# A change to a kernel

A Trainium2 kernel in raw Bass. Each change is traced through the code before it is run; then its result is given, and at the end why.

## The inputs

From the reference program:

~~~python
kernel_name = 'mk_decoder_postln_d1_seqx_r8_80e7e4'
~~~

The reference program's inputs, by name, type and shape:

~~~text
x: float32 [4, 256, 512]
ctx_4096: float32 [4, 1601, 512]
L0_attn_w_qkv: float32 [512, 6144]
L0_attn_w_o: float32 [4096, 512]
L0_xattn_Wq: float32 [1536, 512]
L0_xattn_Wk: float32 [384, 512]
L0_xattn_Wv: float32 [384, 512]
L0_xattn_Wo: float32 [512, 1536]
L0_ffn_lora_A: float32 [8, 16, 512]
L0_ffn_lora_B: float32 [8, 512, 16]
L0_ffn_W: float32 [512, 512]
L0_ffn_bias: float32 [512]
L0_ffn_lora_weights: float32 [8]
~~~

## The kernel

This version passes the check below. Parts that the changes do not touch are left out, as marked.

~~~python
from contextlib import ExitStack
import concourse.bass as bass
import numpy as np
from concourse import mybir
F32 = mybir.dt.float32
F32R = mybir.dt.float32r
ALU = mybir.AluOpType
ACT = mybir.ActivationFunctionType
X = mybir.AxisListType.X
P = 128
BANK = 512
HI, LO = 0, 1
PARTS = ((HI, HI), (HI, LO), (LO, HI))
NEG = -1e30
B, T, D = 4, 256, 512
TOK = B * T
C = D // P
TILES = TOK // P
EPS = 1e-5
KVH, GRP, HD = 8, 4, 128
NHALF, HALF = 2, 512
SCALE_A = HD ** -0.5
FEAT_A = (GRP + 2) * HD
CTX, KV2, G2, HD2 = 1601, 4, 4, 96
# ... lines 25 to 29 left out
NT2 = len(KT2)
CHUNKS2 = [(0, 512), (512, 512), (1024, 512), (1536, S2 - 1536)]
ROWB = HD2
def f(ap):
    return ap.bitcast(F32)
class Sem:
    def __init__(self, nc, stack, name, per=0, start=0):
        self.sem, self.per, self.start = stack.enter_context(nc.semaphore(name)), per, start
    def at(self, g, k):
        return g * self.per + (k + self.start)
TILE_V, TILE_K = GRP + 1, GRP
ROPED = (TILE_K, *range(GRP))
UNITS = 2 * B
HEADS = B * GRP
# ... lines 44 to 137 left out
RING = 5
READS = {"vtr": "proj", "vt": "proj", "vhi": "proj", "vlo": "proj", "swap": "proj", "cos": "proj", "add": "wo",
         "mhi": "mt", "mlo": "mt", "q": "mq"}
FT = 12
# ... lines 142 to 145 left out
CHUNKS = [(i * CH, CH) for i in range(6)] + [(6 * CH, S2 - 6 * CH)]
# ... lines 147 to 150 left out
def ring_places(orders, start=0):
    ringed = [x for x in steps(orders, "pe") if x[0][0] in RINGED]
    return {x: start + i for i, x in enumerate(ringed)}
def self_attention(nc, x_t, x_rows, w_qkv, w_o, cos_t, sin_t, mask, eye, idr, acc, w, raw, wq, wk, wv, ctx_t, wraw, w_kv,
# ... lines 155 to 163 left out
    with ExitStack() as st:
        def sb(name, shape, dt=F32):
            return st.enter_context(nc.sbuf_tensor(name, shape, dt))
        def sem(name, per=0, start=0):
            return Sem(nc, st, name, per, start)
# ... lines 169 to 189 left out
        pr = sb("a_pr", [P, 2, 2, 2, 3 * P], F32R)
# ... lines 191 to 205 left out
        ps_s = st.enter_context(nc.psum_tensor("a_s", [P, BANK], F32))
        ps_t = st.enter_context(nc.psum_tensor("a_t", [P, BANK], F32))
        ps_y = st.enter_context(nc.psum_tensor("a_y_ps", [P, BANK], F32))
# ... lines 209 to 214 left out
        w_hi, w_lo = sem("a_w_hi", C), sem("a_w_lo", C)
# ... lines 216 to 224 left out
        s_made, mx_made = sem("a_s_made", HEADS), sem("a_mx_made", 2 * HEADS, 3)
        crossed = sem("a_crossed", HEADS)
        exp_done, recips, scaled = sem("a_exp_done", HEADS, 2), sem("a_recips", HEADS), sem("a_scaled", 2 * HEADS)
        t_made, p_hi, p_lo = sem("a_t_made", HEADS, 4), sem("a_p_hi", HEADS), sem("a_p_lo", HEADS, 1)
        pv_done, y_hi, y_lo = sem("a_pv_done", UNITS, 2), sem("a_y_hi", UNITS), sem("a_y_lo", UNITS, 1)
# ... lines 230 to 234 left out
        kv_in, h_in, kv_hi, kv_lo, h_hi = (sem(f"a_{k}") for k in ("kv_in", "h_in", "kv_hi", "kv_lo", "h_hi"))
# ... lines 236 to 324 left out
        def _(pe):
# ... lines 326 to 389 left out
            def values(u, g):
                b = u // 2
                pe.wait_ge(v_lo.sem, v_lo.at(g, b // 2 + 1))
                pe.wait_ge(p_lo.sem, p_lo.at(g, 2 * u + 2))
                pe.wait_ge(y_lo.sem, y_lo.at(g, u))
                out = ps_y[:].rearrange("p (h q) -> p h q", h=2)
                for kt in range(2):
                    for i, (a, m) in enumerate(PARTS):
                        mm = pe.matmul(out[:, :, kt * P:T], v[:, b // 2, a, 2 * (b % 2) + kt, :],
                                       pr[:, u % 2, m, :, kt * T:T + kt * P], start=kt == 0 and i == 0,
                                       stop=kt == 1 and i == 2, skip_group_check=True)
                mm.then_inc(pv_done.sem, 1)
# ... lines 402 to 414 left out
            def turn_rows(t, bank):
                pe.wait_ge(x1_done.sem, t + 1)
                for c in range(C):
                    mm = pe.transpose(bank[:, c * P:(c + 1) * P], acc[:, t, c * P:(c + 1) * P], f(idr[:]))
                mm.then_inc(full.sem, 1)
            def queries(step, bank):
# ... lines 421 to 426 left out
                for c in range(C):
                    for a, m in PARTS:
                        mm = pe.matmul(bank[:], wq_s[:, a, c, ft * P:(ft + 1) * P], xt[:, m, c, n * HALF:(n + 1) * HALF],
# ... lines 430 to 459 left out
        def _(act):
# ... lines 461 to 463 left out
            def handle(step, g0, ahead, k, first):
# ... lines 465 to 471 left out
                elif kind == "split_w":
                    c = arg[0]
                    src, s, value = raw_slot(g, c, first)
# ... lines 475 to 478 left out
                elif kind == "split_wo":
                    h = arg[0]
                    src, s, value = raw_slot(g, C + h, first)
# ... lines 482 to 710 left out
SIDE = P // 2
REST = HD2 - SIDE
KX, KL, KD, KE = range(4)
QH, QL, QD, QS = range(4)
TERMS = ((KX, QH, SIDE), (KX, QL, SIDE), (KL, QH, SIDE), (KD, QD, SIDE), (KE, QS, REST + 1))
PASSES = KV2
STEPS = PASSES * NT2
# ... lines 718 to 723 stand in the diff
    for j in range(last):
# ... lines 725 to 727 left out
        s += [("v", j, t) for t in TILES_OF_CHUNK[j]]
# ... lines 729 to 738 stand in the diff
        s += [("max", 0, i) for i in behind.get(x, [])]
# ... lines 740 to 771 stand in the diff
            s += [wo.pop(0)]
        if last and p == 3 and j >= 3:
            s += [y.pop(0)]
        if last and (p, j) == (3, 2):
# ... lines 776 to 782 stand in the diff
        body = attention_steps(b + 1 == B)
        if b + 1 == B:
# ... lines 785 to 791 stand in the diff
    return s
def cross_attention(nc, idr, edges, ctx_t, w_kv, hraw, hid_mem, hid, xt_dram, q_dram, q_out, y_dram, y_out, last_loads,
                    w_mem, woraw, y_first, wt, la, lb, lora_w, bias, x1_dram, out_dram):
    ALPHA_OVER_RANK = 2.0
    proj = projections()
    NP = len(proj)
    NCH = len(CHUNKS)
    w_k, w_v = w_kv[:, :, 0], w_kv[:, :, 1]
    with ExitStack() as st:
        def sb(name, shape, dt=F32):
            return st.enter_context(nc.sbuf_tensor(name, shape, dt))
        def sem(name, per=0, start=0):
            return Sem(nc, st, name, per, start)
        v_mem = nc.sbuf_base
        v = sb("b_v", [P, KV2, 2, NT2, HD2 + 1], F32R)
        kx_mem = nc.sbuf_base
        kx = sb("b_kx", [P, KV2 // 2, 4, S2], F32R)
        q_mem = nc.sbuf_base
        q = sb("b_q", [P, 2, 4, BANK], F32R)
# ... lines 811 to 817 stand in the diff
        sb("b_hid", [P, 2 * 2 * C * CHMAX])
        pf_mem = nc.sbuf_base
        pf = sb("b_pf", [P, 2, 2 * BANK])
        pr_mem = nc.sbuf_base
        pr = sb("b_pr", [P, 2, 2, 2 * BANK], F32R)
        mx = sb("b_mx", [P, 2, 2, 4, len(BLOCKS)])
# ... lines 824 to 843 left out
        ws = over(ws_mem, "c_ws", [P, 2, C, D], F32R)
# ... lines 845 to 848 left out
        lw = sb("c_lw", [P, 1])
# ... lines 850 to 874 stand in the diff
                 "f_full z_done stat_done mean_done eps_done std_done rstd_done normed biased").split()
        (lw_in, bias_in, lb_done, w_full, w_sum, w_hi, w_lo, wo_hi, wo_lo, y_in, y_hi, y_lo, y_full, turned, t_hi,
# ... lines 877 to 880 left out
        END = B - 1
# ... lines 882 to 887 left out
        nth = {x: i for i, x in enumerate(norms)}
        blk = st.enter_context(nc.Block())
        def from_context(j):
            c0, n = CHUNKS[j]
            return min(n, CTXP - c0)
# ... lines 893 to 908 stand in the diff
        def slot(kv):
            return (kv + 2) % KV2
        def spare(arg):
            return arg[-1] == "spare"
        def high_part(act, b, k):
# ... lines 914 to 926 stand in the diff
            if j >= 2:
                act.wait_ge(full.sem, full.at(b, max(k for k, p in enumerate(proj) if p[1] == j - 2) + 1))
            act.activation(hid[:, j % 2, HI, :, 0:n], hraw[:, :, 0:n], ACT.Copy).then_inc(h_hi.sem, 1)
        @blk.sync
        def _(sp):
            def load_chunk(b, j, low_done):
                c0, n = CHUNKS[j]
                own = from_context(j)
                for c in range(C):
                    if low_done is not None:
                        sp.wait_ge(h_lo.sem, low_done + c - (C - 1))
                    sp.dma_start(hraw[:, c, 0:own], ctx_t[b, :, c, c0:c0 + own]).then_inc(h_in.sem, 16)
                if own < n:
                    sp.wait_ge(full.sem, full.at(b, max(k for k, p in enumerate(proj) if p[1] == j - 2) + 1))
                    for c in range(C):
                        sp.dma_start(f(hid[:, j % 2, :, c, own:n]), xt_dram[:, :, c, b * T:(b + 1) * T]).then_inc(text_in[c].sem, 16)
            def load_queries(b, p):
                pair, hp = divmod(p, 2)
                for s in range(2):
                    at = ((2 * pair + s) * G2 + 2 * hp) * HD2
                    src = q_dram[at:at + 2 * HD2, b * T:(b + 1) * T].rearrange("(h d) t -> d h t", h=2)
                    own, again = rest(s)
                    for dst, rows in ((qraw[side(s), 0, :], src[0:SIDE]), (qraw[own, 1, :], src[SIDE:HD2]),
                                      (qraw[again, 1, :], src[SIDE:HD2])):
                        sp.dma_start(dst.rearrange("d (h t) -> d h t", h=2), rows).then_inc(q_in.sem, 16)
# ... lines 952 to 958 stand in the diff
                        sp.dma_start(f(dst), f(src)).then_inc(first_q_in.sem, 16)
            def first_keys(b, block):
                c0, n = BLOCKS[block]
                for s in range(2):
# ... lines 963 to 968 stand in the diff
                sp.dma_start(y_later[:], y_dram[:, b * T:(b + 1) * T].rearrange("(k p) t -> p k t", p=P)).then_inc(y_in, 16)
# ... lines 970 to 972 left out
            for s in range(2):
                at = s * SIDE + REST
                sp.dma_start(f(kx[at:at + 1, :, KE, :]), edges[:, 0:KV2 // 2 * S2].rearrange("o (h s) -> o h s", h=KV2 // 2))\
                  .then_inc(edges_in.sem, 16)
            load_queries(0, 0)
            def handle(step, b):
                kind, *arg = step
                if kind == "hidden":
                    j = arg[0]
                    if j + 1 < NCH:
# ... lines 983 to 991 stand in the diff
                        load_queries(b + 1, 0)
                    else:
                        sp.dma_start(bias_s[:], bias.to_broadcast([P, D])).then_inc(bias_in, 16)
                elif kind == "proj":
                    what, j, i = proj[arg[0]]
                    if (what, i) == ("k", KTILES - 1) and (j % 2 or j == NCH - 1):
                        if j == 1:
                            first_queries(b)
# ... lines 1000 to 1009 stand in the diff
                        sp.wait_ge(s.sem, s.at(1, 0))
                    for dst, src in last_loads:
                        sp.dma_start(dst, src).then_inc(late_in.sem, 16)
                    sp.dma_start(lw[:], lora_w).then_inc(lw_in, 16)
                elif kind == "spread":
                    n = arg[0]
                    p, s = divmod(n, 2)
                    pair, hp = divmod(p, 2)
                    at = ((2 * pair + s) * G2 + 2 * hp) * HD2
                    sp.wait_ge(y_made.sem, y_made.at(b, n + 1))
                    sp.dma_start(y_dram[at:at + 2 * HD2, b * T:(b + 1) * T].rearrange("(h d) t -> d h t", h=2),
                                 y[:, n % 2, :].rearrange("d (h t) -> d h t", h=2)).then_inc(y_out[n % 2].sem, 16)
                elif kind == "split" and b == END:
                    sp.wait_ge(s_made.sem, s_made.at(b, STEPS))
# ... lines 1024 to 1038 left out
        def _(pe):
            def project(k, b):
                kind, j, i = proj[k]
                c0, n = CHUNKS[j]
                if (kind, i) == ("k", 0):
                    pe.wait_ge(h_hi.sem, h_hi.at(b, j + 1))
                if k >= 4:
                    pe.wait_ge(kv_lo.sem, kv_lo.at(b, k - 3))
# ... lines 1047 to 1054 stand in the diff
                        pe.wait_ge(h_lo.sem, h_lo.at(b, j * C + c + 1))
                        if j == NCH - 1:
                            pe.wait_ge(text_in[c].sem, text_in[c].at(b, 16))
                    if (k, c) == (NP - 1, C - 1):
                        shift_row(0, b)
                    for a, m in PARTS:
                        if kind == "k":
                            mm = pe.matmul(bank[:, 0:n], w_k[:, a, c, i * P:(i + 1) * P],
                                           hid[:, j % 2, m, c, 0:n], start=s == 0, stop=s == 3 * C - 1)
                        else:
                            t0, rows = KT2[i]
                            mm = pe.matmul(bank[0:rows, 0:KV2 * HD2], hid[:, j % 2, a, c, t0 - c0:t0 - c0 + rows],
                                           w_v[:, m, c, :], start=s == 0, stop=s == 3 * C - 1)
                        s += 1
                mm.then_inc(full.sem, 1)
# ... lines 1070 to 1094 stand in the diff
                                           kx[side(s), pair, kc, c0:c0 + n], start=kc == KX, stop=kc == KD)
                mm.then_inc(m_full.sem, 1)
            def shift_row(p, b):
                pe.wait_ge(neg_made.sem, neg_made.at(b, p + 1))
                if p == 0:
                    for i in range(8):
                        mm = pe.transpose(ps_m[0:1, i * P:(i + 1) * P].bitcast(F32R), neg[:, 0, i:i + 1], idr[:])
                else:
                    for i in range(8):
                        for r in range(2):
                            at = r * BANK + i * SIDE
                            mm = pe.transpose(ps_m[0:1, at:at + SIDE].bitcast(F32R), neg[side(r), p % 2, i:i + 1],
                                              idr[side(r), side(r)])
                mm.then_inc(row_full.sem, 1)
            def scores(k, b):
                p, t = divmod(k, NT2)
                t0, rows = KT2[t]
# ... lines 1112 to 1122 stand in the diff
                        at = slice(s * SIDE, s * SIDE + deep)
# ... lines 1124 to 1146 stand in the diff
                if t >= 2:
                    pe.wait_ge(z_done, nth[(t - 2, 0)] + 1)
                else:
                    pe.wait_ge(mx_made.sem, mx_made.at(END, UNITS2 * PASSES))
# ... lines 1151 to 1153 left out
                for k in range(FT):
# ... lines 1155 to 1160 left out
                    for i, (a, m) in enumerate(PARTS):
                        mm = pe.matmul(ps_y[t % 2], y_c[b % 2][:, k, a, (t % 2) * P:(t % 2 + 1) * P], wo_s[:, k, m, :],
                                       start=k == 0 and i == 0, stop=k == FT - 1 and i == 2)
                mm.then_inc(y_full, 1)
            def turn(t):
                pe.wait_ge(normed, nth[(t, 0)] + 1)
# ... lines 1167 to 1174 stand in the diff
            def feed(t):
                pe.wait_ge(t_hi, t + 1)
                pe.wait_ge(t_lo, t + 1)
                pe.wait_ge(w_lo, C)
# ... lines 1179 to 1181 left out
                for c in range(C):
                    for a, m in PARTS:
                        mm = pe.matmul(fed(t), x2t[t % 2][:, a, c * P:(c + 1) * P], ws[:, m, c, :], start=i == 0,
                                       stop=i == 3 * C - 1)
                        i += 1
                mm.then_inc(f_full, 1)
            def adapters(c0):
                if c0 == 0:
                    pe.wait_ge(lb_done, 1)
                    pe.wait_ge(exp_done.sem, exp_done.at(END, STEPS))
# ... lines 1192 to 1210 left out
            feed(TILES - 1)
        @blk.scalar
# ... lines 1213 to 1219 stand in the diff
                act.wait_ge(full.sem, full.at(b, k + 1))
                if what == "v":
                    rows = KT2[i][1]
                    act.activation(v[0:rows, :, HI, i, 0:HD2],
                                   bank_of(k)[0:rows, 0:KV2 * HD2].rearrange("p (h d) -> p h d", h=KV2), ACT.Copy)\
                       .then_inc(kv_hi.sem, 1)
                elif i < KTILES - 1:
                    act.activation(kx[:, i, KX, c0:c0 + n], bank_of(k)[:, 0:n], ACT.Copy).then_inc(kv_hi.sem, 1)
# ... lines 1228 to 1232 left out
            def handle(step, b):
# ... lines 1234 to 1236 left out
                elif kind == "proj":
                    if arg[0] < NP - 1:
                        project_high(arg[0], b)
# ... lines 1240 to 1252 stand in the diff
                        project_high(NP - 1, b)
                elif kind == "scores":
                    k = arg[0]
                    if k:
                        high_part(act, b, k - 1)
# ... lines 1258 to 1263 stand in the diff
                    if b == END:
                        for c in range(C):
                            act.wait_ge(w_sum, c + 1)
                            act.activation(ws[:, HI, c, :], wt[:, c, :], ACT.Copy).then_inc(w_hi, 1)
# ... lines 1268 to 1282 stand in the diff
                    n = arg[0]
                    act.wait_ge(recs_made.sem, recs_made.at(b, n + 1))
                    for i in range(32, HD2, 32):
                        s = act.activation(recs[i:i + 32, :], recs[0:32, :], ACT.Copy)
                    s.then_inc(spread.sem, 1)
            run(act, handle)
            def split_y(b, k0, n):
# ... lines 1290 to 1292 left out
                act.activation(y_c[b % 2][:, k0:k0 + n, HI, :], y_later[:, k0:k0 + n, :], ACT.Copy).then_inc(y_hi, n)
            def turned_high(t):
# ... lines 1295 to 1297 left out
                act.activation(x2t[t % 2][:, HI, :], ps_t, ACT.Copy).then_inc(t_hi, 1)
# ... lines 1299 to 1308 left out
        @blk.vector
# ... lines 1310 to 1316 stand in the diff
            dve.memset(f(v[:, :, LO, 0:tail, HD2]), 0.0).then_inc(const_made.sem, 1)
            dve.memset(f(v[:, :, :, tail, :]), 0.0).then_inc(zero_made.sem, 1)
            dve.wait_ge(zero_made.sem, 1)
            dve.memset(f(v[0:SIDE, :, HI, tail, HD2]), 1.0).then_inc(const_made.sem, 1)
            dve.memset(f(v[SIDE:KT2[tail][1], :, HI, tail, HD2]), 1.0).then_inc(const_made.sem, 1)
            def project_low(k, b):
                what, j, i = proj[k]
                c0, n = CHUNKS[j]
                dve.wait_ge(kv_hi.sem, kv_hi.at(b, k + 1))
                if what == "v":
                    rows = KT2[i][1]
                    dve.tensor_tensor(v[0:rows, :, LO, i, 0:HD2],
                                      bank_of(k)[0:rows, 0:KV2 * HD2].rearrange("p (h d) -> p h d", h=KV2),
                                      f(v[0:rows, :, HI, i, 0:HD2]), ALU.subtract).then_inc(kv_lo.sem, 1)
                elif i < KTILES - 1:
                    dve.tensor_tensor(kx[:, i, KL, c0:c0 + n], bank_of(k)[:, 0:n], f(kx[:, i, KX, c0:c0 + n]), ALU.subtract)\
                       .then_inc(kv_lo.sem, 1)
                else:
# ... lines 1335 to 1338 left out
                    s.then_inc(kv_lo.sem, 1)
            def handle(step, b):
                kind, *arg = step
                if kind == "proj":
                    if arg[0] < NP - 2:
                        project_low(arg[0], b)
                elif kind == "max":
                    p, i = arg
# ... lines 1347 to 1353 stand in the diff
                        dve.reduce_max(neg[:, p % 2, :], mx[:, p % 2].rearrange("p s t k -> p (s t) k"), X, negate=True)\
                           .then_inc(neg_made.sem, 1)
                        if p == 0:
                            project_low(NP - 2, b)
# ... lines 1358 to 1360 left out
                    dve.tensor_scalar(lb, lb, lw[:, 0:1], ALPHA_OVER_RANK, ALU.mult, ALU.mult).then_inc(lb_done, 1)
# ... lines 1362 to 1382 stand in the diff
                    dve.reciprocal(rec[:], recs[0:32, :].rearrange("p (b j) -> p b j", j=32)[:, :, 0]).then_inc(recips.sem, 1)
                    dve.wait_ge(recips.sem, recips.at(b, n + 1))
                    dve.transpose(recs[0:32, :], rec[:].rearrange("p (b o) -> p b o", o=1).to_broadcast([32, BANK // 32, 32]))\
# ... lines 1386 to 1388 left out
            def split_turned(t):
                dve.wait_ge(t_hi, t + 1)
                dve.tensor_tensor(x2t[t % 2][:, LO, :], ps_t, f(x2t[t % 2][:, HI, :]), ALU.subtract).then_inc(t_lo, 1)
            def add_bias(t):
                dve.wait_ge(turned, t + 1)
                dve.tensor_tensor(x2[:, t % 3, :], x2[:, t % 3, :], bias_s[:], ALU.add).then_inc(biased, 1)
            def add(i):
# ... lines 1396 to 1406 left out
            def normalise(i):
# ... lines 1408 to 1419 left out
                dve.tensor_scalar(row, row, mv[:, s, 0:1], rstd[:, s:s + 1], ALU.subtract, ALU.mult).then_inc(normed, 1)
            for i, (t, which) in enumerate(norms):
# ... lines 1422 to 1429 left out
                add(i)
# ... lines 1431 to 1434 left out
        def _(pool):
# ... lines 1436 to 1441 stand in the diff
                kind, *arg = step
                if kind == "hidden":
# ... lines 1444 to 1450 left out
                    for c in range(C):
                        pool.tensor_tensor(hid[:, j % 2, LO, c, 0:n], hraw[:, c, 0:n], f(hid[:, j % 2, HI, c, 0:n]),
                                           ALU.subtract).then_inc(h_lo.sem, 1)
                elif kind == "wo2":
                    k = arg[0]
                    pool.wait_ge(wo_hi, k + 1)
                    pool.tensor_tensor(wo_s[:, k, LO, :], woraw[:, k, :], f(wo_s[:, k, HI, :]), ALU.subtract).then_inc(wo_lo, 1)
                elif kind == "y2":
                    k = arg[0]
                    pool.wait_ge(late_in.sem, 16 * len(last_loads))
                    pool.wait_ge(wo_lo, FT)
# ... lines 1462 to 1477 stand in the diff
                    s = y_out[n % 2]
# ... lines 1479 to 1492 stand in the diff
                    pool.wait_ge(y_hi, FT * b + k + 4)
                    if k == 0:
                        pool.wait_ge(normed, nth[(2 * b - 2, 0)] + 1)
                    pool.tensor_tensor(y_c[b % 2][:, k:k + 4, LO, :], y_later[:, k:k + 4, :],
                                       f(y_c[b % 2][:, k:k + 4, HI, :]), ALU.subtract).then_inc(y_lo, 4)
def program(nc, x_t, x_rows, w_qkv, w_o, cos_t, sin_t, mask, eye, ctx_t, wq, wk, wv, wo2, w_t, lora_a, lora_bt,
            lora_w, bias, out):
    FT = H2 * HD2 // P
    x1_dram = nc.dram_tensor("x1_rows", [P, TILES, D], F32).ap()
    xt_dram = nc.dram_tensor("x1_t", [P, 2, C, TOK], F32).ap()
    q_dram = nc.dram_tensor("queries", [H2 * HD2, TOK], F32).ap()
    edges = nc.dram_tensor("edges", [1, P * EDGE], F32).ap()
    y_dram = nc.dram_tensor("attended", [H2 * HD2, TOK], F32).ap()
    with ExitStack() as outer:
        def sb(stack, name, shape, dt=F32):
            return stack.enter_context(nc.sbuf_tensor(name, shape, dt))
        def arena(stack, name, nbytes):
            base = nc.sbuf_base
            stack.enter_context(nc.sbuf_tensor(name, [P, nbytes // 4], F32))
            return base
        def at(address, name, shape, dt=F32):
            return nc.alloc_sbuf_tensor_at(name, shape, dt, offset=address)
# ... lines 1515 to 1519 left out
        with ExitStack() as st:
            acc = st.enter_context(nc.sbuf_tensor("acc", [P, TILES, D], F32, side="right"))
# ... lines 1522 to 1529 left out
        y_first, wt = at(hid_mem, "y_first", [P, FT, T]), at(hid_mem + 4 * FT * T, "wt", [P, C, D])
# ... lines 1531 to 1536 left out
def kernel(x, ctx_4096, L0_attn_w_qkv, L0_attn_w_o, L0_xattn_Wq, L0_xattn_Wk, L0_xattn_Wv, L0_xattn_Wo,
# ... lines 1538 to 1543 left out
    rows = x.reshape(TOK, D)
# ... lines 1545 to 1552 left out
    keys, queries = np.arange(T)[None, None, :], np.arange(P)[:, None, None] + P * np.arange(2)[None, :, None]
# ... lines 1554 to 1583 left out
~~~

## The check

Each version is built for the chip and then run in the instruction-level simulator with its race detector on. The run must end, and the outputs must be finite and agree with the reference within bounds. A version can fail by a data race, a semaphore race, a deadlock, NaN or inf, wrong values, a read of memory that it has not written, or a refusal by the build. The simulator fills memory that was never written with NaN and refuses most reads of bytes that still belong to an earlier tile. The race detector takes semaphore waits and drains, with what follows from them, as order. Queue order serves between TensorE's matmuls and transposes, except in the row-tile case below; on another engine it does not order a compute instruction's write after an earlier compute instruction's read, whatever the distance. It also counts as data races, when nothing orders them, two engines on one PSUM bank and 32-partition quadrant, reads included; two matmuls from different row tiles of one tiling mode into one bank and quadrant; and two Pool instructions in which different Q7 cores both read or both write the same 16 partitions, the cores being counted from each operand's start partition. A wait on an engine's compute instruction covers its earlier compute instructions. Most reads of SBUF or PSUM bytes last written under another tensor's name are refused, padding included.

## Change 1, to the kernel above

~~~diff
--- before.py
+++ after.py
@@ -718,6 +718,7 @@
 OUTS = 2 * PASSES
 BLOCKS = [(i * BANK, min(BANK, S2 - i * BANK)) for i in range(4)]
 UNITS2 = 4 * len(BLOCKS)
+LOWS = 768
 def projections():
     last = len(CHUNKS) - 1
     s = []
@@ -729,10 +730,9 @@
     return s + [("v", last, t) for t in TILES_OF_CHUNK[last]]
 def projection_steps(ahead):
     last = len(CHUNKS) - 1
-    behind = {("k", 2, 0): [0], ("k", 2, 2): [1], ("v", 2, 4): [2], ("v", 2, 5): [3],
-              ("k", 4, 0): [4], ("k", 4, 2): [5], ("v", 4, 8): [6], ("v", 4, 9): [7],
-              ("k", 6, 1): [8], ("k", 6, 2): [9, 10], ("v", 5, 10): [11],
-              ("v", 5, 11): [12], ("v", 6, 14): [13, 14], ("v", 6, 12): [15]}
+    behind = {("k", 2, 2): [0], ("v", 2, 4): [1], ("v", 2, 5): [2], ("k", 3, 0): [3],
+              ("k", 4, 2): [4], ("v", 4, 8): [5], ("v", 4, 9): [6], ("k", 5, 0): [7],
+              ("v", 5, 10): [8, 9], ("v", 5, 11): [10, 11], ("v", 6, 14): [12, 13], ("v", 6, 12): [14, 15]}
     s = []
     for k, x in enumerate(projections()):
         s += [("proj", k)]
@@ -740,32 +740,33 @@
         if x[0] == "k" and x[2] == 0 and x[1] < last and not (ahead and x[1] == 0):
             s += [("hidden", x[1] + 1)]
         if x == ("k", 0, 2) and not ahead:
-            s += [("queries", 0)]
+            s += [("queries", 0, 0), ("queries", 0, 1)]
         if x == ("k", 1, 2):
-            s += [("queries", 1)]
+            s += [("queries", 1, 0), ("queries", 1, 1)]
     return s + [("row", 0)]
 def attention_steps(last):
-    s = []
+    s, left = [], []
     twice = (3, 6, 9, 12)
     wo, y = [("wo2", k) for k in range(FT)], [("y2", k) for k in range(FT)]
     for k in range(STEPS):
         p, j = divmod(k, NT2)
-        units = []
-        if p + 1 < PASSES and 1 <= j <= 12:
-            first = j - 1 + sum(x < j for x in twice)
-            units = [("max", p + 1, i) for i in range(first, first + 1 + (j in twice))]
-        step = [("scores", k)] + units[:-1] + [("pv", k - 2)] * (k >= 2) + units[-1:]
-        s += step if j else step[::-1]
-        if j == 0 and p in (1, 2):
-            s += [("queries", p + 1)]
+        if j == 0:
+            left = [("max", p + 1, i) for i in range(UNITS2) if p + 1 < PASSES]
+        n = (2 if j < 2 else 1) if p == 0 else 0 if j == 0 else 1 + (j in twice)
+        units, left = left[:n], left[n:]
+        before, behind = [[("pv", k - 2, i)] * (k >= 2) for i in range(2)]
+        scores = [("scores", k)]
+        s += (scores + before if j == 2 else before + scores) + behind + units
+        if p in (1, 2) and j < 2:
+            s += [("queries", p + 1, j)]
         if p + 1 < PASSES and j == 13:
             s += [("row", p + 1)]
         if p and j in (4, 7):
             s += [("sums", 2 * (p - 1) + j // 7)]
         if p and j in (5, 8):
             s += [("spread", 2 * (p - 1) + j // 8)]
-        if p == 3 and j == 2:
-            s += [("queries", 0, "next")]
+        if p == 3 and j in (2, 3):
+            s += [("queries", 0, j - 2, "next")]
         if p in (1, 2) and j == 8:
             s += [("hidden", p - 1, "spare", "next")]
         if last and p == 2 and j >= 3:
@@ -776,7 +777,7 @@
             s += [("lora",)]
     return s + [("split", STEPS - 1)]
 def schedule_b():
-    tail = [("pv", STEPS - 2), ("pv", STEPS - 1)]
+    tail = [("pv", k, i) for k in (STEPS - 2, STEPS - 1) for i in range(2)]
     ends = [(what, n) for n in (OUTS - 2, OUTS - 1) for what in ("sums", "spread")]
     s = [(x, 0) for x in projection_steps(False)]
     for b in range(B):
@@ -785,7 +786,7 @@
             return s + [(x, b) for x in body + [("first_rows",)] + tail + ends if x[-1] != "next"]
         s += [(x[:-1], b + 1) if x[-1] == "next" else (x, b) for x in body]
         head = projection_steps(True)
-        s += [(x, b + 1) for x in head[:2]] + [(x, b) for x in tail]
+        s += [(x, b) for x in tail[:2]] + [(x, b + 1) for x in head[:2]] + [(x, b) for x in tail[2:]]
         for i, x in enumerate(ends):
             s += [(y, b + 1) for y in head[2 + 2 * i:4 + 2 * i]] + [(x, b)]
         s += [(x, b + 1) for x in head[2 + 2 * len(ends):]]
@@ -811,7 +812,6 @@
         qraw_mem = nc.sbuf_base
         qraw = sb("b_qraw", [P, 2, BANK])
         o = sb("b_o", [P, 2, BANK])
-        o_more = sb("b_o_more", [HD2 + 1, 2, BANK])
         y = sb("b_y", [HD2, 2, BANK])
         recs = sb("b_recs", [HD2, BANK])
         sb("b_gap", [P, (hid_mem - nc.sbuf_base) // 4])
@@ -850,25 +850,26 @@
         stats, mv = sb("c_stats", [P, 2, 6]), sb("c_mv", [P, 2, 2])
         std, rstd = sb("c_std", [P, 2]), sb("c_rstd", [P, 2])
         ps_s = st.enter_context(nc.psum_tensor("b_s", [P, 2 * BANK], F32))
-        ps_m = st.enter_context(nc.psum_tensor("b_m", [P, 2 * BANK], F32))
-        ps_o = st.enter_context(nc.psum_tensor("b_o_ps", [P, 4 * BANK], F32))
+        ps_m = st.enter_context(nc.psum_tensor("b_m", [P, 4 * BANK], F32))
+        ps_o = st.enter_context(nc.psum_tensor("b_o_ps", [P, 2 * BANK], F32))
         ps_w = [ps_s[:, i * BANK:(i + 1) * BANK] for i in range(2)]
         ps_f = [ps_o[:, i * BANK:(i + 1) * BANK] for i in range(2)]
         ps_y = [ps_m[:, i * BANK:(i + 1) * BANK] for i in range(2)]
-        ps_t = ps_o[:, 2 * BANK:3 * BANK]
+        ps_t = ps_m[:, 2 * BANK:3 * BANK]
         const_made, zero_made = sem("b_const_made"), sem("b_zero_made")
         edges_in, late_in = sem("b_edges_in"), sem("b_late_in")
         h_in, text_in = sem("b_h_in", 16 * C * NCH), [sem(f"b_text_in{c}", 16) for c in range(C)]
         h_hi, h_lo = sem("b_h_hi", NCH), sem("b_h_lo", NCH * C)
-        q_in, q_hi, q_lo = sem("b_q_in", 16 * 6 * PASSES), sem("b_q_hi", PASSES), sem("b_q_lo", PASSES)
+        q_in, q_hi, q_lo = sem("b_q_in", 16 * 6 * PASSES), sem("b_q_hi", 2 * PASSES), sem("b_q_lo", 2 * PASSES)
         full, kv_hi, kv_lo = sem("b_full", NP), sem("b_kv_hi", NP), sem("b_kv_lo", NP)
         first_q_in, first_k_in = sem("b_first_q_in", 64), [sem(f"b_first_k_in{i}", 64) for i in range(len(BLOCKS))]
-        ends_in = sem("b_ends_in", 64)
+        ends_in = [sem(f"b_ends_in{i}", 32 * (len(BLOCKS), 1)[i]) for i in range(KV2 // 2)]
         m_full, mx_made = sem("b_m_full", UNITS2 * PASSES), sem("b_mx_made", UNITS2 * PASSES, 1)
         neg_made, row_full, row_made = sem("b_neg_made", PASSES), sem("b_row_full", PASSES), sem("b_row_made", PASSES)
         s_made, exp_done = sem("b_s_made", STEPS), sem("b_exp_done", STEPS, 1)
-        p_hi, p_lo, pv_done = sem("b_p_hi", STEPS), sem("b_p_lo", STEPS, 2), sem("b_pv_done", 2 * STEPS)
-        o_low, o_high, o_sum = sem("b_o_low", OUTS, 2), sem("b_o_high", OUTS, 2), sem("b_o_sum", OUTS)
+        p_hi, pv_done = sem("b_p_hi", STEPS), sem("b_pv_done", STEPS)
+        p_lo, p_rest = sem("b_p_lo", STEPS, 2), sem("b_p_rest", STEPS, 2)
+        o_out = [sem(f"b_o_out{s}", PASSES) for s in range(2)]
         columns, recips, recs_made, spread = (sem(f"b_{k}", OUTS) for k in ("columns", "recips", "recs_made", "spread"))
         y_made = sem("b_y_made", OUTS, 2)
         names = ("lw_in bias_in lb_done w_full w_sum w_hi w_lo wo_hi wo_lo y_in y_hi y_lo y_full turned t_hi t_lo "
@@ -893,16 +894,16 @@
         def fed(t):
             return ps_f[t % 2] if t < TILES - 1 else ps_y[t % 2 - 1]
         def bank_of(k):
-            tile = (ps_s, ps_o)[k % 4 // 2]
+            tile = ps_s if k % 4 < 2 else ps_m[:, 2 * BANK:4 * BANK] if k < 4 else ps_o
             return tile[:, (k % 2) * BANK:(k % 2 + 1) * BANK]
         def side(s):
             return slice(s * SIDE, (s + 1) * SIDE)
         def rest(h):
             return slice((h % 2) * SIDE, (h % 2) * SIDE + REST), slice((h % 2) * SIDE + REST, (h % 2 + 1) * SIDE)
-        def sum_of(s, r):
-            return ps_o[0:HD2 + 1, (2 * s + r) * BANK:(2 * s + r + 1) * BANK]
-        def maxima_in(p, i):
-            return ps_o[:, 2 * BANK:4 * BANK] if p == 0 and i % 2 else ps_m
+        def sum_of(s):
+            return ps_o[0:HD2 + 1, s * BANK:(s + 1) * BANK]
+        def maxima_in(i):
+            return ps_m[:, i % 2 * 2 * BANK:(i % 2 + 1) * 2 * BANK]
         def run(e, handle):
             for step, b in schedule_b():
                 handle(step, b)
@@ -914,13 +915,13 @@
             rows = KT2[k % NT2][1]
             act.wait_ge(exp_done.sem, exp_done.at(b, k + 1))
             if k >= 2:
-                act.wait_ge(pv_done.sem, pv_done.at(b, 2 * (k - 1)))
+                act.wait_ge(pv_done.sem, pv_done.at(b, k - 1))
             act.activation(pr[0:rows, k % 2, HI, :], pf[0:rows, k % 2, :], ACT.Copy).then_inc(p_hi.sem, 1)
-        def low_part(dve, b, k):
+        def low_part(e, b, k, at, done):
             rows = KT2[k % NT2][1]
-            dve.wait_ge(p_hi.sem, p_hi.at(b, k + 1))
-            dve.tensor_tensor(pr[0:rows, k % 2, LO, :], pf[0:rows, k % 2, :], f(pr[0:rows, k % 2, HI, :]),
-                              ALU.subtract).then_inc(p_lo.sem, 1)
+            e.wait_ge(p_hi.sem, p_hi.at(b, k + 1))
+            e.tensor_tensor(pr[0:rows, k % 2, LO, at], pf[0:rows, k % 2, at], f(pr[0:rows, k % 2, HI, at]),
+                            ALU.subtract).then_inc(done.sem, 1)
         def split_hidden(act, b, j):
             n = from_context(j)
             act.wait_ge(h_in.sem, h_in.at(b, 16 * C * (j + 1)))
@@ -952,7 +953,7 @@
             def first_queries(b):
                 if b:
                     sp.wait_ge(pv_done.sem, pv_done.at(b, 0))
-                sp.wait_ge(q_hi.sem, q_hi.at(b, 1))
+                sp.wait_ge(q_hi.sem, q_hi.at(b, 2))
                 for s in range(2):
                     for dst, src in ((q_first[0:SIDE, s, :], q[side(s), 0, QH, :]),
                                      (q_first[SIDE:HD2, s, :], q[rest(s)[0], 0, QD, :])):
@@ -963,6 +964,8 @@
                     for dst, src in ((k_first[0:SIDE, s, c0:c0 + n], kx[side(s), 0, KX, c0:c0 + n]),
                                      (k_first[SIDE:HD2, s, c0:c0 + n], kx[rest(s)[0], 0, KD, c0:c0 + n])):
                         sp.dma_start(f(dst), f(src)).then_inc(first_k_in[block].sem, 16)
+                for s in range(2):
+                    sp.dma_start(f(kx[rest(s)[0], 0, KE, c0:c0 + n]), f(kx[rest(s)[0], 0, KD, c0:c0 + n])).then_inc(ends_in[0].sem, 16)
             def load_attended(b):
                 for s in y_out:
                     sp.wait_ge(s.sem, s.at(b + 1, 0))
@@ -983,9 +986,9 @@
                         load_chunk(b, j + 1, h_lo.at(b, (j + 1) * C))
                     elif b < END:
                         load_chunk(b + 1, 0, h_lo.at(b, NCH * C))
-                elif kind == "queries":
+                elif kind == "queries" and arg[1] == 1:
                     p = arg[0]
-                    sp.wait_ge(q_lo.sem, q_lo.at(b, p + 1))
+                    sp.wait_ge(q_lo.sem, q_lo.at(b, 2 * (p + 1)))
                     if p + 1 < PASSES:
                         load_queries(b, p + 1)
                     elif b < END:
@@ -1000,10 +1003,8 @@
                         sp.wait_ge(kv_hi.sem, kv_hi.at(b, arg[0] + 1))
                         first_keys(b, j // 2)
                         if j == NCH - 1:
-                            for pair in range(KV2 // 2):
-                                for s in range(2):
-                                    sp.dma_start(f(kx[rest(s)[0], pair, KE, :]), f(kx[rest(s)[0], pair, KD, :]))\
-                                      .then_inc(ends_in.sem, 16)
+                            for s in range(2):
+                                sp.dma_start(f(kx[rest(s)[0], 1, KE, :]), f(kx[rest(s)[0], 1, KD, :])).then_inc(ends_in[1].sem, 16)
                 elif kind == "scores" and arg[0] == 0 and b == END:
                     sp.wait_ge(full.sem, full.at(b, NP))
                     for s in y_out:
@@ -1047,8 +1048,9 @@
                 elif k < 2:
                     pe.wait_ge(exp_done.sem, exp_done.at(b, 0))
                 else:
-                    pe.wait_ge(o_low.sem, o_low.at(b, -1))
-                    pe.wait_ge(o_high.sem, o_high.at(b, -1))
+                    pe.wait_ge(mx_made.sem, mx_made.at(b, 0))
+                if k in (6, 7) and b:
+                    pe.wait_ge(o_out[k - 6].sem, o_out[k - 6].at(b, 0))
                 bank, s = bank_of(k), 0
                 for c in range(C):
                     if (kind, i) == ("k", 0):
@@ -1070,25 +1072,22 @@
             def coarse(p, i, b):
                 block, t = divmod(i, 4)
                 c0, n = BLOCKS[block]
-                out, at = maxima_in(p, i), slice(t * P, (t + 1) * P)
+                out, at = maxima_in(i), slice(t * P, (t + 1) * P)
+                if p == 0 and i == 0:
+                    pe.wait_ge(kv_lo.sem, kv_lo.at(b, 4))
+                pe.wait_ge(mx_made.sem, mx_made.at(b, UNITS2 * p + i - 1))
                 if p == 0:
                     if i == 0:
                         pe.wait_ge(first_q_in.sem, first_q_in.at(b, 64))
                     if t == 0:
                         pe.wait_ge(first_k_in[block].sem, first_k_in[block].at(b, 64))
-                    if i == 1:
-                        pe.wait_ge(o_low.sem, o_low.at(b, 0))
-                        pe.wait_ge(o_high.sem, o_high.at(b, 0))
-                    if i >= 2:
-                        pe.wait_ge(mx_made.sem, mx_made.at(b, i - 1))
                     for s in range(2):
                         mm = pe.matmul(out[:, s * BANK:s * BANK + n], q_first[:, s, at], k_first[:, s, c0:c0 + n],
                                        start=True, stop=True)
                 else:
                     pair = p // 2
                     if i == 0:
-                        pe.wait_ge(q_hi.sem, q_hi.at(b, p + 1))
-                    pe.wait_ge(mx_made.sem, mx_made.at(b, UNITS2 * p + i))
+                        pe.wait_ge(q_hi.sem, q_hi.at(b, 2 * (p + 1)))
                     for kc, qc in ((KX, QH), (KD, QD)):
                         for s in range(2):
                             mm = pe.matmul(out[:, s * BANK:s * BANK + n], q[side(s), p % 2, qc, at],
@@ -1112,11 +1111,12 @@
                 if k == 0:
                     if b == 0:
                         pe.wait_ge(edges_in.sem, 32)
-                    pe.wait_ge(ends_in.sem, ends_in.at(b, 64))
                     pe.wait_ge(kv_lo.sem, kv_lo.at(b, NP - 2))
                 if t == 0:
+                    if p % 2 == 0:
+                        pe.wait_ge(ends_in[p // 2].sem, ends_in[p // 2].at(b + 1, 0))
                     pe.wait_ge(row_made.sem, row_made.at(b, p + 1))
-                    pe.wait_ge(q_lo.sem, q_lo.at(b, p + 1))
+                    pe.wait_ge(q_lo.sem, q_lo.at(b, 2 * (p + 1)))
                 pe.wait_ge(exp_done.sem, exp_done.at(b, k))
                 for i, (kc, qc, deep) in enumerate(TERMS):
                     for s in range(2):
@@ -1124,23 +1124,26 @@
                         mm = pe.matmul(ps_s[0:rows, s * BANK:(s + 1) * BANK], kx[at, p // 2, kc, t0:t0 + rows],
                                        q[at, p % 2, qc, :], start=i == 0, stop=i == len(TERMS) - 1)
                 mm.then_inc(s_made.sem, 1)
-            def values(k, b):
+            def values(k, part, b):
                 p, t = divmod(k, NT2)
-                pe.wait_ge(p_hi.sem, p_hi.at(b, k + 1))
-                pe.wait_ge(p_lo.sem, p_lo.at(b, k + 1))
-                if k == 0:
-                    pe.wait_ge(kv_lo.sem, kv_lo.at(b, NP))
-                    if b == 0:
-                        pe.wait_ge(const_made.sem, 5)
-                for s in range(2):
-                    if t == 0:
-                        pe.wait_ge(o_low.sem, o_low.at(b, 2 * p + s - 1))
-                        pe.wait_ge(o_high.sem, o_high.at(b, 2 * p + s - 1))
-                    for i, (a, m) in enumerate(PARTS):
-                        for r in range(2):
-                            mm = pe.matmul(sum_of(s, r), v[side(r), slot(2 * (p // 2) + s), a, t, :],
-                                           pr[side(r), k % 2, m, s * BANK:(s + 1) * BANK],
-                                           start=t == 0 and i == 0, stop=t == NT2 - 1 and i == 2)
+                if part == 0:
+                    pe.wait_ge(p_hi.sem, p_hi.at(b, k + 1))
+                    pe.wait_ge(p_lo.sem, p_lo.at(b, k + 1))
+                    pe.wait_ge(p_rest.sem, p_rest.at(b, k + 1))
+                    if k == 0:
+                        pe.wait_ge(kv_lo.sem, kv_lo.at(b, NP))
+                        if b == 0:
+                            pe.wait_ge(const_made.sem, 5)
+                    if t == 0 and p:
+                        for s in o_out:
+                            pe.wait_ge(s.sem, s.at(b, p))
+                for i, (a, m) in enumerate(PARTS):
+                    for r in range(2):
+                        s = (r + k + part) % 2
+                        mm = pe.matmul(sum_of(s), v[side(r), slot(2 * (p // 2) + s), a, t, :],
+                                       pr[side(r), k % 2, m, s * BANK:(s + 1) * BANK],
+                                       start=t == 0 and part == 0 and i == 0, stop=t == NT2 - 1 and part == 1 and i == 2)
+                if part == 1:
                     mm.then_inc(pv_done.sem, 1)
             def output(t):
                 b = t // 2
@@ -1167,8 +1170,8 @@
                 if t:
                     pe.wait_ge(t_lo, t)
                 else:
-                    pe.wait_ge(o_low.sem, o_low.at(END, OUTS))
-                    pe.wait_ge(o_high.sem, o_high.at(END, OUTS))
+                    for s in o_out:
+                        pe.wait_ge(s.sem, s.at(END, PASSES))
                 for c in range(C):
                     mm = pe.transpose(ps_t[:, c * P:(c + 1) * P].bitcast(F32R), x2_bits[:, t % 3, c * P:(c + 1) * P], idr[:])
                 mm.then_inc(turned, 1)
@@ -1213,7 +1216,6 @@
         def _(act):
             act.sem_inc(h_hi.sem, 1)
             act.sem_inc(exp_done.sem, 1)
-            act.sem_inc(o_low.sem, 2)
             def project_high(k, b):
                 what, j, i = proj[k]
                 c0, n = CHUNKS[j]
@@ -1240,13 +1242,13 @@
                 elif kind == "row":
                     p = arg[0]
                     act.wait_ge(row_full.sem, row_full.at(b, p + 1))
-                    act.wait_ge(q_lo.sem, q_lo.at(b, p + 1))
+                    act.wait_ge(q_lo.sem, q_lo.at(b, 2 * (p + 1)))
                     for s in range(2):
                         at = s * SIDE + REST
                         dst, src = q[at:at + 1, p % 2, QS, :], ps_m[0:1, s * BANK:(s + 1) * BANK]
                         if p:
                             dst = dst.rearrange("o (t r j) -> o t r j", t=4, r=2)
-                            src = ps_m[0:1, :].rearrange("o (r k t j) -> o k t r j", r=2, k=2, t=4)[:, s]
+                            src = ps_m[0:1, 0:2 * BANK].rearrange("o (r k t j) -> o k t r j", r=2, k=2, t=4)[:, s]
                         last = act.activation(dst, src, ACT.Copy)
                     last.then_inc(row_made.sem, 1)
                     if p == 0:
@@ -1258,6 +1260,7 @@
                     rows = KT2[k % NT2][1]
                     act.wait_ge(s_made.sem, s_made.at(b, k + 1))
                     act.wait_ge(p_lo.sem, p_lo.at(b, k - 1))
+                    act.wait_ge(p_rest.sem, p_rest.at(b, k - 1))
                     act.activation(pf[0:rows, k % 2, :], ps_s[0:rows, :], ACT.Exp, scale=SCALE_B).then_inc(exp_done.sem, 1)
                 elif kind == "split":
                     high_part(act, b, arg[0])
@@ -1268,15 +1271,14 @@
                 elif kind == "wo2":
                     k = arg[0]
                     act.wait_ge(late_in.sem, 16 * len(last_loads))
-                    act.wait_ge(pv_done.sem, pv_done.at(b, 2 * 2 * NT2))
+                    act.wait_ge(pv_done.sem, pv_done.at(b, 2 * NT2))
                     act.activation(wo_s[:, k, HI, :], woraw[:, k, :], ACT.Copy).then_inc(wo_hi, 1)
-                elif kind == "pv" and arg[0] % NT2 == NT2 - 1:
+                elif kind == "pv" and arg[0] % NT2 == NT2 - 1 and arg[1] == 1:
                     k = arg[0]
-                    for s in range(2):
-                        n = 2 * (k // NT2) + s
-                        act.wait_ge(pv_done.sem, pv_done.at(b, 2 * k + s + 1))
-                        act.wait_ge(y_made.sem, y_made.at(b, n - 1))
-                        act.activation(o[0:HD2 + 1, s, :], sum_of(s, 0), ACT.Copy).then_inc(o_low.sem, 1)
+                    n = 2 * (k // NT2)
+                    act.wait_ge(pv_done.sem, pv_done.at(b, k + 1))
+                    act.wait_ge(y_made.sem, y_made.at(b, n - 1))
+                    act.activation(o[0:HD2 + 1, 0, :], sum_of(0), ACT.Copy).then_inc(o_out[0].sem, 1)
                     if (b, k) == (END, STEPS - 1):
                         act.activation(std[:, 1:2], f(idr[:, 0:1]), ACT.Sqrt)
                 elif kind == "spread":
@@ -1310,7 +1312,6 @@
         def _(dve):
             dve.sem_inc(mx_made.sem, 1)
             dve.sem_inc(p_lo.sem, 2)
-            dve.sem_inc(o_high.sem, 2)
             dve.memset(o[HD2:P, :, :], 1.0).then_inc(const_made.sem, 1)
             tail = NT2 - 1
             dve.memset(f(v[:, :, HI, 0:tail, HD2]), 1.0).then_inc(const_made.sem, 1)
@@ -1347,7 +1348,7 @@
                     block, t = divmod(i, 4)
                     n = BLOCKS[block][1]
                     dve.wait_ge(m_full.sem, m_full.at(b, UNITS2 * p + i + 1))
-                    dve.reduce_max(mx[:, p % 2, :, t, block], maxima_in(p, i).rearrange("p (s k) -> p s k", s=2)[:, :, 0:n], X)\
+                    dve.reduce_max(mx[:, p % 2, :, t, block], maxima_in(i).rearrange("p (s k) -> p s k", s=2)[:, :, 0:n], X)\
                        .then_inc(mx_made.sem, 1)
                     if i == UNITS2 - 1:
                         dve.wait_ge(mx_made.sem, mx_made.at(b, UNITS2 * (p + 1)))
@@ -1362,21 +1363,20 @@
                 elif kind == "scores" and arg[0] or kind == "split":
                     if arg[0] == 1 and kind == "scores":
                         project_low(NP - 1, b)
-                    low_part(dve, b, arg[0] - (kind == "scores"))
+                    low_part(dve, b, arg[0] - (kind == "scores"), slice(0, LOWS), p_lo)
                     if kind == "split" and b == END:
                         for c in range(C):
                             dve.wait_ge(w_full, c + 1)
                             dve.tensor_tensor(wt[:, c, :], ps_w[c % 2], wt[:, c, :], ALU.add).then_inc(w_sum, 1)
-                elif kind == "pv" and arg[0] % NT2 == NT2 - 1:
+                elif kind == "pv" and arg[0] % NT2 == NT2 - 1 and arg[1] == 1:
                     k = arg[0]
-                    for s in range(2):
-                        n = 2 * (k // NT2) + s
-                        dve.wait_ge(pv_done.sem, pv_done.at(b, 2 * k + s + 1))
-                        dve.wait_ge(y_made.sem, y_made.at(b, n - 1))
-                        dve.tensor_copy(o_more[:, s, :], sum_of(s, 1)).then_inc(o_high.sem, 1)
+                    n = 2 * (k // NT2) + 1
+                    dve.wait_ge(pv_done.sem, pv_done.at(b, k + 1))
+                    dve.wait_ge(y_made.sem, y_made.at(b, n - 1))
+                    dve.tensor_copy(o[0:HD2 + 1, 1, :], sum_of(1)).then_inc(o_out[1].sem, 1)
                 elif kind == "sums":
                     n = arg[0]
-                    dve.wait_ge(o_sum.sem, o_sum.at(b, n + 1))
+                    dve.wait_ge(o_out[n % 2].sem, o_out[n % 2].at(b, n // 2 + 1))
                     dve.wait_ge(y_made.sem, y_made.at(b, n))
                     dve.transpose(recs[0:32, :], o[HD2:P, n % 2, :]).then_inc(columns.sem, 1)
                     dve.wait_ge(columns.sem, columns.at(b, n + 1))
@@ -1436,6 +1436,7 @@
             for s in y_out:
                 pool.sem_inc(s.sem, 16)
             pool.sem_inc(y_made.sem, 2)
+            pool.sem_inc(p_rest.sem, 2)
             pool.sem_inc(h_in.sem, 16 * C)
             pool.sem_inc(h_lo.sem, C)
             def handle(step, b):
@@ -1462,16 +1463,12 @@
                     pool.tensor_copy(y_in0[:, k, HI, :], y_first[:, k, :]).then_inc(y_hi, 1)
                     pool.wait_ge(y_hi, k + 1)
                     pool.tensor_tensor(y_in0[:, k, LO, :], y_first[:, k, :], f(y_in0[:, k, HI, :]), ALU.subtract).then_inc(y_lo, 1)
-                elif kind == "split" and b == END:
-                    for c in range(C):
-                        pool.wait_ge(w_hi, c + 1)
-                        pool.tensor_tensor(ws[:, LO, c, :], wt[:, c, :], f(ws[:, HI, c, :]), ALU.subtract).then_inc(w_lo, 1)
-                elif kind == "pv" and arg[0] % NT2 == NT2 - 1:
-                    for s in range(2):
-                        n = 2 * (arg[0] // NT2) + s
-                        pool.wait_ge(o_low.sem, o_low.at(b, n + 1))
-                        pool.wait_ge(o_high.sem, o_high.at(b, n + 1))
-                        pool.tensor_tensor(o[0:HD2 + 1, s, :], o[0:HD2 + 1, s, :], o_more[:, s, :], ALU.add).then_inc(o_sum.sem, 1)
+                elif kind == "scores" and arg[0] or kind == "split":
+                    low_part(pool, b, arg[0] - (kind == "scores"), slice(LOWS, 2 * BANK), p_rest)
+                    if kind == "split" and b == END:
+                        for c in range(C):
+                            pool.wait_ge(w_hi, c + 1)
+                            pool.tensor_tensor(ws[:, LO, c, :], wt[:, c, :], f(ws[:, HI, c, :]), ALU.subtract).then_inc(w_lo, 1)
                 elif kind == "spread":
                     n = arg[0]
                     pool.wait_ge(spread.sem, spread.at(b, n + 1))
@@ -1479,14 +1476,14 @@
                     pool.wait_ge(s.sem, s.at(b, 16 * (n // 2)))
                     pool.tensor_tensor(y[:, n % 2, :], recs[:], o[0:HD2, n % 2, :], ALU.mult).then_inc(y_made.sem, 1)
                 elif kind == "queries":
-                    p = arg[0]
+                    p, part = arg
+                    hi, lo = (QH, QL) if part == 0 else (QD, QS)
                     pool.wait_ge(q_in.sem, q_in.at(b, 16 * 6 * (p + 1)))
                     if NT2 * (p - 1) + b * STEPS > 0:
                         pool.wait_ge(s_made.sem, s_made.at(b, NT2 * (p - 1)))
-                    pool.tensor_copy(q[:, p % 2, QH:QS:QD - QH, :], qraw[:]).then_inc(q_hi.sem, 1)
-                    pool.wait_ge(q_hi.sem, q_hi.at(b, p + 1))
-                    pool.tensor_tensor(q[:, p % 2, QL:QS + 1:QD - QH, :], qraw[:], f(q[:, p % 2, QH:QS:QD - QH, :]),
-                                       ALU.subtract).then_inc(q_lo.sem, 1)
+                    pool.tensor_copy(q[:, p % 2, hi, :], qraw[:, part, :]).then_inc(q_hi.sem, 1)
+                    pool.wait_ge(q_hi.sem, q_hi.at(b, 2 * p + part + 1))
+                    pool.tensor_tensor(q[:, p % 2, lo, :], qraw[:, part, :], f(q[:, p % 2, hi, :]), ALU.subtract).then_inc(q_lo.sem, 1)
             run(pool, handle)
             for b in range(1, B):
                 for k in range(0, FT, 4):
~~~

### Trace

1. The hunks, in order.
 - `LOWS = 768`; `behind`, `attention_steps` and `schedule_b` reorder steps. "pv" and "queries" steps each become two parts.
 - `o_more` is dropped. `ps_m` grows from 2 to 4 banks, `ps_o` shrinks from 4 to 2, and `ps_t` moves to `ps_m` bank 2.
 - Semaphores: `q_hi`/`q_lo` per 2*PASSES, `ends_in` a pair (128 and 32), `pv_done` one per step, new `p_rest` (start 2) and `o_out[2]`; `o_low`, `o_high`, `o_sum` go.
 - `bank_of`, `sum_of(s)`, `maxima_in(i)` remap banks. `low_part` takes an engine and a column slice.
 - SP: the KE copy of pair 0 moves into `first_keys`; query waits are doubled.
 - PE: waits in `project`, `coarse`, `scores`, `turn`; `values(k, part, b)` is rewritten.
 - ACT, DVE, Pool: output copies, split low parts, split queries.

2. Schedule counts. For p=0, units per step are 2, 2, then 1 from j=2: 2+2+12 = 16 at j=13, before `("row", p + 1)`. For p>=1 they are 0 at j=0, then 12 steps plus the 4 in `twice`, again 16 by j=12. The `behind` lists cover 0 to 15 once. The counts close.

3. PSUM size and projection banks. 2+4+2 = 8 banks of 2 KiB, which fits. Projections 2 and 3 use `ps_m` banks 2-3 after `mx_made.at(b, 0)`, which for b>0 counts every earlier maximum. Projections 6 and 7 use `ps_o` banks 0 and 1 and wait for `o_out[0]` and `o_out[1]` at (b, 0), matching the bank numbers. Later ones ride on `kv_lo.at(b, k - 3)`.

4. Coarse maxima. Unit i waits for `mx_made.at(b, UNITS2*p+i-1)`; with start 1 this means i-1 units reduced, so unit i-2 has left the same half of `ps_m`. For p=0, i=0 the wait `kv_lo.at(b, 4)` clears projections 0-3. Can the row read of `ps_m[0:1, ...]` collide with the next coarse? For p>=1 no units come at j=0, and `scores` at t=0 waits for `row_made` before j=1. That line closes it.

5. Query halves. Part 0 writes QH and QL from `qraw[:, 0]`, part 1 QD and QS from `qraw[:, 1]`, the same pairing as the strided form. `q_hi.at(b, 2 * p + part + 1)` counts in order. At p=1, j=1, coarse(2,0) waits for q_hi of 6 while Pool issues part 1 later in the list. Is that a cycle? Pool's preceding work is the low part of k-1, which needs only scores(k-1), issued earlier on PE. No cycle. All operands start at partition 0, so the Q7 cores stay on their own partitions.

6. Low parts. DVE writes columns 0:768 and Pool 768:1024 of `pr[.., LO]`. Both wait for `p_hi`, which follows `pv_done.at(b, k - 1)`, so PE has left the slot. Exp k overwrites `pf` slot k%2 after `p_lo.at(b, k - 1)` and `p_rest.at(b, k - 1)`, meaning k-1 low parts done, step k-2 among them. `pool.sem_inc(p_rest.sem, 2)` supplies the start. This closes.

7. `ends_in`. `first_keys` runs for 4 blocks with 2 DMAs of 16 each: 128 = 32*4. Pair 1 gives 32. The waits at p=0 and p=2 ask for exactly `at(b + 1, 0)`. The KE rows `rest(s)[0]` leave the edge row alone. This closes.

8. Outputs. ACT copies `sum_of(0)` and DVE `sum_of(1)`, different banks, after `pv_done.at(b, k + 1)`, which the last matmul of part 1 raises. `values` at t=0, p>0 waits for both `o_out` at p. `o` is reused after `y_made.at(b, n - 1)`, that is, after output n-2 is made. For the tail, `turn(0)` waits for all `o_out`. This closes.

9. `values`, by hand. Before, `sum_of(s, r)` gave each row tile r its own bank, four in all. Now `s = (r + k + part) % 2` and `sum_of(s)` has one bank per s. The operand `v[side(r), ...]` has 64 rows, so r=0 is the row tile at partition 0 and r=1 the one at 64; the output is partitions 0-96 in both.
 Take k=0. Part 0: r=0 writes bank 0, r=1 writes bank 1, three times each. Part 1: r=0 writes bank 1, r=1 writes bank 0. So bank 1 is written by row tile 64 in part 0 and by row tile 0 in part 1, on the same quadrants and the same columns.
 From part 1 of k to part 0 of k+1 the map stays: (r+k+1)%2 both times. The swap happens only inside a step.

10. Are the two parts ordered? The waits in `values` all stand under `if part == 0:`; part 1 has none, and part 0 increments nothing, since `pv_done` is raised `if part == 1`. Is an order supplied by a step between them? For most j the list is `before + scores + behind`, so scores(k) stands between pv(k-2,0) and pv(k-2,1). It waits for `exp_done.at(b, k)`, the exp of step k-1, which waited for scores(k-1), issued before pv(k-2,0). That wait therefore covers nothing of part 0. The scores matmuls are also 64-row tiles, contractions of 64 and 33, so they bring no other tiling mode.
 At j=2 even this goes: `scores + before + behind` puts pv(k-2,0) and pv(k-2,1) side by side. The first such place is k=2 in batch 0: part 0 ends with row tile 64 into bank 1, and the next matmul is row tile 0 into bank 1. The tail lists both parts adjacent too.

11. Could PE's program order serve? The Trainium skill's tensor engine page says matmuls start and end in program order, yet runs different row tiles concurrently about 4 ns apart. Its PSUM page says that different row tiles cannot access the same bank at the same time, that software must synchronise them, and that two such writes into one bank and quadrant raised a collision. The check likewise excepts row tiles from queue order. The PE dispatcher is among the lines left out, but where the two parts stand side by side no increment marks the end of part 0, so no semaphore wait there could name it.

12. Accumulation flags. `start` is set only in part 0 at t=0, i=0, once per bank because the two r use different banks; part 1 adds. The sums would be arithmetically right, so the fault is not wrong values by the formula.

13. Weighing. Steps 2 to 8 close the schedule, counts and remapped banks without a deadlock or unwritten read. Step 10 stays open: row tiles 0 and 64 write one PSUM bank and quadrant with no wait between, first at pv(0,0) and pv(0,1) of batch 0, on every schedule. The forecast is a data race there, before any output is compared.

Verdict before the run: it fails with a data race (chance of passing: 12 in 100).

### Result

The version failed with a data race.

~~~text
PsumBankConflict: PSUM bank conflict (core 0): PE WRITE(b_o_ps) and the earlier PE WRITE(b_o_ps) both use PSUM bank 7, partitions 0-31, and nothing orders them: the earlier instruction is PE instruction #4236 and engine PE is only synchronized with PE instructions through #4212. PSUM collision: two Tensor Engine matmuls from different row tiles (stationary operands at SBUF partitions 64 and 0, tiling mode 64x128) write the same PSUM bank quadrant (partitions 0-96 and 0-96) without ordering. The PE array runs different row tiles of one tiling mode concurrently; on trn2 this is NRT error 1004 (PSUM_COLLISION) at 4 or more fp32 columns per matmul and silently wrong sums at 1-2 columns.
Prior Instruction I-6473 :  PE Matmult out=[dt.float32@b_o_ps_set+512:[[1024, 97], [1, 512]]] in=[dt.float32r@b_pr_set+262656:[[4096, 64], [1, 512]], dt.float32r@b_v_set+755145:[[11640, 64], [1, 97]]] start_tensor_calc=False stop_tensor_calc=False tile_size=(64, 128) tile_position=(64, 0) 
Current Instruction I-6474 :  PE Matmult out=[dt.float32@b_o_ps_set+512:[[1024, 97], [1, 512]]] in=[dt.float32r@b_pr_set+512:[[4096, 64], [1, 512]], dt.float32r@b_v_set+8730:[[11640, 64], [1, 97]]] start_tensor_calc=False stop_tensor_calc=False tile_size=(64, 128) tile_position=(0, 0) 
~~~

## Trying a fix

Steps 9 to 11 found it: in bank 7 (`ps_o` bank 1), I-6473 at tile_position (64, 0) ends part 0 and I-6474 at (0, 0) opens part 1. PE is synchronized only through #4212, before #4236. Part 0 needs its own completion count, awaited by part 1, everywhere including the tail.

~~~diff
--- before.py
+++ after.py
@@ -870,4 +870,5 @@
         p_hi, pv_done = sem("b_p_hi", STEPS), sem("b_pv_done", STEPS)
         p_lo, p_rest = sem("b_p_lo", STEPS, 2), sem("b_p_rest", STEPS, 2)
+        pv_half = sem("b_pv_half", STEPS)
         o_out = [sem(f"b_o_out{s}", PASSES) for s in range(2)]
         columns, recips, recs_made, spread = (sem(f"b_{k}", OUTS) for k in ("columns", "recips", "recs_made", "spread"))
@@ -1138,4 +1139,6 @@
                         for s in o_out:
                             pe.wait_ge(s.sem, s.at(b, p))
+                else:
+                    pe.wait_ge(pv_half.sem, pv_half.at(b, k + 1))
                 for i, (a, m) in enumerate(PARTS):
                     for r in range(2):
@@ -1144,6 +1147,5 @@
                                        pr[side(r), k % 2, m, s * BANK:(s + 1) * BANK],
                                        start=t == 0 and part == 0 and i == 0, stop=t == NT2 - 1 and part == 1 and i == 2)
-                if part == 1:
-                    mm.then_inc(pv_done.sem, 1)
+                mm.then_inc((pv_half, pv_done)[part].sem, 1)
             def output(t):
                 b = t // 2
~~~

Part 1 of step k now waits for `b * STEPS + k + 1` half steps, raised by the last matmul of each part 0, so its six matmuls are ordered before the row tiles swap banks. Between steps the mapping stays, so nothing else needs a wait. The wait names only earlier PE work, so no cycle arises. One more semaphore could exceed the total, and later remapped banks or overlays in left-out lines could hide a second fault. Chance of passing: 83 in 100.

The patched version passed the check.

The pass confirms that the `pv_half` wait orders part 1 behind part 0; the patched version was not run on a chip. It cures the fault, and the bank map, the dropped `o_more` and the split low parts stay. It gives up the overlap of row tiles across the swap: at j == 2 and in the tail the parts are adjacent, so part 1 waits at once. The printed lines show no other place to mend.

## Why change 1 failed

The Trainium skill's PSUM page gives the deciding rule: different row tiles of one tiling mode must not write one bank and quadrant at once, and software has to keep them apart. Before the change, `sum_of(s, r)` gave each row tile its own bank, so no order was needed.

The fault is real on a chip too: the page measured error 1004 at 4 or more columns, and these matmuls write 512.

The trace in hindsight. The trace's forecast was right. Steps 9 and 10 decided it; step 10 named the exact pair, pv(0,0) and pv(0,1) of batch 0.

Step 5 is false in "which needs only scores(k-1)": the low part waits for `p_hi`, and `high_part` for k-1 waits on `pv_done.at(b, k-2)`, so pv(k-3) is needed too. PE issues pv(k-3) earlier in its list, so no cycle follows. Step 6 is too broad in saying that `p_hi` follows `pv_done.at(b, k - 1)`: `high_part` waits for it only under `if k >= 2:`. For k < 2 in a later batch, the `o_out` waits of projections 6 and 7 stand before scores(0) on PE, so the slot is free there too.

The result settles what step 11 left open about the PE dispatcher: nothing there orders the parts. The patched version keeps the schedule and the bank map that steps 2 to 8 closed, and adds only `pv_half`, its increment and its wait. No second fault showed.

To carry over. When matmuls of different row tiles of one tiling mode are moved to share PSUM banks, list per bank and quadrant which row tile writes it in turn, and look at each change of tile for a completion wait, a drain or an order that follows from them, because PE program order does not supply it.
